# A change to a kernel

A Trainium2 kernel in raw Bass. Each change is traced through the code before it is run; then its result is given, and at the end why.

## The inputs

The reference program's inputs, by name, type and shape:

~~~text
x: float32 [2048, 128]
adj: float32 [2048, 2048]
L0_gnn_W: float32 [128, 128]
L0_gnn_a: float32 [64, 1]
L0_gnn_gamma: float32 [128]
L0_gnn_beta: float32 [128]
L0_ffn_Wq_pk: float32 [128, 1024]
L0_ffn_pk_keys: float32 [2, 128, 8, 64]
L0_ffn_Wq: float32 [128, 1024]
L0_ffn_keys_table: float32 [131072, 128]
L0_ffn_values_table: float32 [131072, 128]
L0_ffn_Wo: float32 [1024, 128]
L1_gnn_H_v: float32 [128, 1]
L1_ffn_router_w: float32 [32, 128]
L1_ffn_router_b: float32 [32]
L1_ffn_W1: float32 [32, 128, 32]
L1_ffn_b1: float32 [32, 32]
L1_ffn_W2: float32 [32, 32, 128]
L1_ffn_b2: float32 [32, 128]
~~~

## The kernel

This version passes the check below. Parts that the changes do not touch are left out, as marked.

~~~python
from contextlib import ExitStack
import concourse.bass as bass
from concourse import mybir
from concourse.alu_op_type import AluOpType as ALU
F32 = mybir.dt.float32
BF16 = mybir.dt.bfloat16
U32 = mybir.dt.uint32
I32 = mybir.dt.int32
ACT = mybir.ActivationFunctionType
AX = mybir.AxisListType.X
P = 128
EPS = 1e-5
HIDE = -1e30
ds = bass.ds
# ... lines 15 to 24 left out
def build_network(nc, x, adj, W, WT, a, gamma, beta, WqpkT, pkT, Wq, kv_table, Wo, Hv,
                  router_wT, router_b, W1, b1, W2, b2, out):
    N = x.shape[0]
    T = N // P
    GH, GD = 4, 32
    H, K = 8, 16
    E = router_wT.shape[1]
    EC = W1.shape[1] // P
    KEYS_PER_HEAD = kv_table.shape[0] // H
# ... lines 34 to 48 stand in the diff
        if first >= 0:
            for _ in range(rounds):
                chunks_before.append(chunks_before[-1] + H * len(chunk_widths(first, rounds)))
    x1_dram = nc.dram_tensor("x1_dram", [N, P], F32, kind="Internal").ap()
    x2_dram = nc.dram_tensor("x2_dram", [N, P], F32, kind="Internal").ap()
    with ExitStack() as ctx:
        def sb(name, shape, dt=F32):
            return ctx.enter_context(nc.sbuf_tensor(name, shape, dt))
        def sem(name):
            return ctx.enter_context(nc.semaphore(name))
        TILE_KV = 2 * H * P
        kv = sb("kv", [P, T, TILE_KV])
        last3 = kv[:, T - 3:T, :].rearrange("p t n -> p (t n)")
        h_all = last3[:, 0:N]
        masked_dst = last3[:, 2048:2048 + N]
        edge_hide = last3[:, 4096:5120].bitcast(BF16)[:, 0:N]
# ... lines 65 to 71 stand in the diff
        pt_sb = sb("pt_sb", [P, 2, 512])
# ... lines 73 to 79 stand in the diff
        cand = sb("cand", [P, 2, K * K])
        ident = sb("ident", [P, P])
        identb = sb("identb", [P, P], BF16)
        sel_head = sb("sel_head", [96, GH, P], BF16)
# ... lines 84 to 87 left out
        wo_pair = sb("wo_pair", [P, 2, P])
        qT = sb("qT", [P, 2, P])
        o_sb = sb("o_sb", [P, 2, P])
        y_acc = sb("y_acc", [P, P])
# ... lines 92 to 130 left out
        scores = sb("scores", [P, T])
# ... lines 132 to 136 left out
        oT_sb = qT
# ... lines 138 to 171 left out
        wide = ctx.enter_context(nc.psum_tensor("wide", [P, 2048], F32))
        turn = [ctx.enter_context(nc.psum_tensor(f"turn{i}", [P, 512], F32)) for i in range(2)]
        rowsum = ctx.enter_context(nc.psum_tensor("rowsum", [P, 512], F32))
        acc = ctx.enter_context(nc.psum_tensor("acc", [P, 512], F32))
        turnb = [t[:, :].bitcast(BF16) for t in turn]
        (c_mem, c_ln, c_x, c_w, c_pk, c_ab, c_ablock, c_adj, c_ident, c_wa_in, c_wa, c_wa_sb, c_mix, c_mix_sb, c_xn, c_xT,
         c_xT_sb, c_h, c_sd, c_h_sb, c_sd_sb, c_d3, c_d3_sb, c_hide, c_pool, c_zero) = [
            sem("start_" + n) for n in
            "mem ln x w pk ab ablock adj ident wa_in wa wa_sb mix mix_sb xn xT xT_sb h sd h_sb sd_sb d3 d3_sb hide pool zero".split()]
        dst_shown, dst_used, gat_logit, gat_exp, gat_turned, gat_copied, gat_summed, gat_out = [
            sem("gat_" + n) for n in "shown used logit exp turned copied summed out".split()]
        sims_made, sims_in, picks_done, top_ready, top_exp = [
# ... lines 184 to 190 stand in the diff
            y_used = [sem("att_" + n) for n in
# ... lines 192 to 198 stand in the diff
            moe_made, moe_relu, moe_out = [sem("moe_" + n) for n in
            "xn3 xn3T xn3Tin route hot turned in hid relu masked made relu2 out".split()]
# ... lines 201 to 206 stand in the diff
            return {
                "graph": t + 4 if has(4) else None,
                "pick": t + 3 if has(3) else None,
                "fetch": t + 1 if has(1) else None,
                "attend": t if has(0) else None,
                "widths": chunk_widths(first, rounds) if has(0) else None,
                "chunks": (chunks_before[first] + (H * len(chunk_widths(first, rounds))) * i) if has(0) else None,
# ... lines 214 to 216 left out
        def every_round(eng, body):
            for first, rounds in plan:
                if rounds == 1:
                    body(stages(first, rounds, 0))
                else:
                    with eng.Fori(0, rounds) as i:
                        body(stages(first, rounds, i))
        def tail_sync(sp):
            sp.wait_ge(sims_made, STEPS * T)
            sp.dma_start(w1_sb, W1).then_inc(t_w, 16)
            sp.dma_start(w2_sb, W2.rearrange("(c p) n -> p c n", p=P)).then_inc(t_w, 16)
# ... lines 228 to 246 stand in the diff
                               in_=sel_expert.rearrange("e c (q n) -> e c q n", q=4),
                               compare_op=ALU.not_equal, fill=1.0, base=0,
                               pattern=[[-4, EC], [-1, 4], [0, 32]], channel_multiplier=1).then_inc(t_sel, 1)
# ... lines 250 to 256 stand in the diff
                mm = pe.matmul(wide[:, t * P:(t + 1) * P], att_p[:, t * P:(t + 1) * P], ident[:, :],
                               start=True, stop=True)
            mm.then_inc(score_shown, 1)
            pe.wait_ge(score_in, 1)
            pe.wait_ge(t_w, 16 * 5)
            pe.wait_ge(t_sel, 1)
            with pe.Fori(0, T // 4) as u:
# ... lines 264 to 270 stand in the diff
                for j in range(4):
                    mm = pe.transpose(turn[0][:, j * P:(j + 1) * P], xn3[:, j, :], ident[:, :])
                mm.then_inc(xn3T_made, 1)
                pe.wait_ge(xn3T_in, u + 1)
                for j in range(4):
                    mm = pe.matmul(turn[1][:, j * E:(j + 1) * E], xn3T[:, j, :], rw_sb, start=True, stop=True)
                mm.then_inc(route_made, 1)
                pe.wait_ge(route_hot, u + 1)
                for j in range(4):
                    mm = pe.transpose(turn[0][0:E, j * P:(j + 1) * P], onehot[:, j, :], ident[:, :])
# ... lines 281 to 293 stand in the diff
                    for c in range(EC):
                        mm = pe.matmul(dst, hid[:, c, j * P:(j + 1) * P], w2_sb[:, c, :], start=False, stop=(c == EC - 1))
                mm.then_inc(moe_made, 1)
                pe.wait_ge(moe_relu, u + 1)
        def tail_scalar(act, copy_chunks):
            act.wait_ge(score_shown, 1)
            act.activation(score_b, wide[:, 0:N], ACT.Copy).then_inc(score_in, 1)
# ... lines 301 to 307 stand in the diff
                act.wait_ge(xn3T_made, u + 1)
                act.activation(xn3T, turn[0][:, :].rearrange("p (j n) -> p j n", j=4), ACT.Copy).then_inc(xn3T_in, 1)
                act.wait_ge(hot_turned, u + 1)
                act.activation(onehotT, turn[0][0:E, :], ACT.Copy)
                act.activation(onehotTb, turn[0][0:E, :], ACT.Copy).then_inc(hot_in, 1)
                for c in range(EC):
                    act.wait_ge(hid_made, EC * u + c + 1)
# ... lines 315 to 326 stand in the diff
               .then_inc(score_rows, 1)
            dve.wait_ge(score_in, 1)
            dve.wait_ge(t_w, 16 * 5)
            def mix_logits(u, j):
                b = j % 2
                dve.wait_ge(t_adj[b], 16 * (2 * u + j // 2 + 1))
                dve.tensor_tensor(logit[:, b, 0:N], adj_sb[:, b, 0:N], score_b, ALU.mult)
                dve.drain()
                dve.tensor_scalar(adj_sb[:, b, 0:N], adj_sb[:, b, 0:N], 0.0, HIDE, ALU.is_equal, ALU.mult)
                dve.drain()
                dve.tensor_tensor_reduce(logit[:, b, 0:N], logit[:, b, 0:N], adj_sb[:, b, 0:N], 1.0, -3e38, ALU.add,
# ... lines 338 to 340 left out
                dve.tensor_scalar(mix_nm[:, j:j + 1], mix_m[:, j:j + 1], -1.0, None, ALU.mult).then_inc(mix_logit, 1)
            def mix_out(u, j):
# ... lines 343 to 349 left out
                dve.scalar_tensor_tensor(x3[:, j, :], (acc, rowsum)[j % 2][:, 0:P], mix_r[:, j:j + 1], x2_in[:, j, :],
                                         ALU.mult, ALU.add).then_inc(x3_made, 1)
            with dve.Fori(0, T // 4) as u:
                mix_logits(u, 0)
                mix_logits(u, 1)
                dve.wait_ge(t_x2, 16 * (u + 1))
# ... lines 356 to 385 left out
                for c in range(EC):
                    dve.wait_ge(hid_relu, EC * u + c + 1)
                    dve.tensor_tensor(hid[:, c, :], hid[:, c, :], wide[:, 1024 + (c % 2) * 512:1536 + (c % 2) * 512],
                                      ALU.mult).then_inc(hid_masked, 1)
                dve.wait_ge(moe_relu, u + 1)
                dve.tensor_tensor(y_moe, y_moe, x3, ALU.add).then_inc(moe_out, 1)
# ... lines 392 to 394 left out
        def _(sp):
# ... lines 396 to 408 left out
            def one_round(st):
                g, t = st["graph"], st["attend"]
                if g is not None:
# ... lines 412 to 420 stand in the diff
                        after(sp, q_made, n)
                        sp.dma_start(wq_pair[:, :], Wq[:, ds(s * 2 * P, 2 * P)]).then_inc(wq_in, 16)
                        after(sp, y_made, n)
# ... lines 424 to 432 stand in the diff
                    sp.dma_start(x2_dram[ds(t * P, P), :], y_acc[:, :]).then_inc(x2_out, 16)
            every_round(sp, one_round)
            tail_sync(sp)
        @block.gpsimd
        def _(pool):
# ... lines 438 to 441 left out
            pool.memset(sel_head[:, :, :], 0.0)
            pool.iota(iota_i[:, :], [[KEYS_PER_HEAD, H], [0, K]], base=0, channel_multiplier=0).then_inc(c_pool, 1)
# ... lines 444 to 465 left out
            pool.affine_select(out=sel_head[:, :, :], in_=sel_head[:, :, :], compare_op=ALU.not_equal, fill=1.0,
# ... lines 467 to 470 left out
            def one_round(st):
                r = st["fetch"]
                if r is None:
                    return
                wait_alone(pool, idx_ready, r + 1)
# ... lines 476 to 488 stand in the diff
                                    bass.IndirectOffsetOnAxis(idx_now[:, half, slot * GROUP + k:slot * GROUP + k + 1], 0),
                                ).then_inc(row_in[slot], 16)
            every_round(pool, one_round)
# ... lines 492 to 498 stand in the diff
                               pkT_sb[:, c * P:(c + 1) * P], start=True, stop=True)
            mm.then_inc(c_mix, 1)
            pe.wait_ge(c_wa_in, 16)
            pe.wait_ge(c_ablock, 1)
            pe.matmul(acc[:, 0:2 * GH], wt_sb[:, :], a_block[:, :], start=True, stop=True).then_inc(c_wa, 1)
# ... lines 504 to 506 left out
            for t in range(T):
                mm = pe.transpose(wide[:, t * P:(t + 1) * P], x_all[:, t, :], ident[:, :])
            mm.then_inc(c_xT, 1)
            pe.wait_ge(c_xT_sb, 1)
            pe.wait_ge(c_wa_sb, 1)
            for t in range(T):
                mm = pe.matmul(acc[:, t * 8:t * 8 + 8], xnT_all[:, t * P:(t + 1) * P], wa[:, :], start=True, stop=True)
            mm.then_inc(c_sd, 1)
            pe.wait_ge(c_w, 16)
            for t in range(T):
                mm = pe.matmul(wide[:, t * P:(t + 1) * P], xnT_all[:, t * P:(t + 1) * P], gat_w[:, :],
                               start=True, stop=True)
            mm.then_inc(c_h, 1)
            pe.wait_ge(c_sd_sb, 1)
            for t in range(T):
                nat = (dst_nat if t < 8 else dst_nat2)[:, (t % 8) * 96:(t % 8) * 96 + 96]
                mm = pe.transpose(turnb[t // 8][0:96, (t % 8) * P:(t % 8 + 1) * P], nat, identb[:, :])
            mm.then_inc(c_d3, 1)
            pe.wait_ge(c_d3_sb, 1)
# ... lines 526 to 540 stand in the diff
                    for b in range(widths[q]):
                        col = (4 * q + b) * P
                        mm = pe.transpose(turn[q % 2][:, b * P:(b + 1) * P], probs[:, col:col + P], ident[:, :])
                    mm.then_inc(turned, 1)
                turns(0)
                for q in range(len(widths)):
                    if q + 1 < len(widths):
                        turns(q + 1)
                    pe.wait_ge(copied, count + q + 1)
                    for b in range(widths[q]):
                        mm = pe.matmul(dst, pt_sb[:, q % 2, b * P:(b + 1) * P], rhs(4 * q + b),
                                       start=(q + b == 0), stop=(q == len(widths) - 1 and b == widths[q] - 1))
                return mm
# ... lines 554 to 581 stand in the diff
                                               start=True, stop=True)
# ... lines 583 to 626 stand in the diff
                    wait_alone(pe, k_kept, t + 1)
                    wait_alone(pe, v_kept, t + 1)
                with pe.Fori(0, STEPS) as s:
# ... lines 630 to 641 stand in the diff
                if g is not None:
                    pe.wait_ge(xn1_made, g + 1)
                    pe.transpose(turn[0][:, 0:P], xn_tmp[:, :], ident[:, :]).then_inc(xn1T_made, 1)
# ... lines 645 to 653 left out
        def _(act):
            act.wait_ge(c_mix, 1)
            act.activation(mix_keys[:, :], wide[:, :], ACT.Copy).then_inc(c_mix_sb, 1)
            act.wait_ge(c_xT, 1)
            act.activation(xnT_all, wide[:, 0:N], ACT.Copy).then_inc(c_xT_sb, 1)
            act.wait_ge(c_h, 1)
            act.activation(h_all, wide[:, 0:N], ACT.Copy).then_inc(c_h_sb, 1)
            act.wait_ge(c_d3, 1)
            for i in range(T // 8):
                last = act.activation(dst3[:, i * 1024:(i + 1) * 1024], turnb[i][0:96, :], ACT.Copy)
# ... lines 664 to 685 stand in the diff
                        m = STEPS * k + s
                        act.wait_ge(sims_made, m + 1)
# ... lines 688 to 719 stand in the diff
                                       ACT.Copy).then_inc(oT_in, 1)
                with act.Fori(0, STEPS) as s:
                    step(s)
                if r is not None:
                    if isinstance(r, int) and r == 0:
                        act.wait_ge(c_zero, 1)
                    act.wait_ge(v_turned, r + 1)
                    act.activation(kv[:, ds(r, 1), H * P:2 * H * P], wide[:, 0:H * P].rearrange("p (o n) -> p o n", o=1),
                                   ACT.Copy).then_inc(v_kept, 1)
# ... lines 729 to 734 left out
            tail_scalar(act, copy_chunks)
        @block.vector
        def _(dve):
            def inverse_root(var, n):
                v, y, q, z = (rs[:, i, 0:n] for i in range(4))
                dve.tensor_scalar(v, var, EPS, None, ALU.add)
                dve.drain()
                dve.tensor_scalar(rs_i[:, 0, 0:n], v.bitcast(I32), 1, None, ALU.logical_shift_right)
# ... lines 743 to 756 stand in the diff
                dve.bn_stats(stats[:, 0, :], src)
                dve.drain()
# ... lines 759 to 761 left out
                return dve.tensor_scalar(dst, src, moments[:, 0, 0:1], y, ALU.subtract, ALU.mult)
# ... lines 763 to 783 left out
            dve.tensor_copy(wa[:, :], acc[:, 0:2 * GH]).then_inc(c_wa_sb, 1)
# ... lines 785 to 803 left out
            dve.sem_inc(c_sd_sb, 1)
            dve.wait_ge(c_mem, 64)
            dve.wait_ge(c_d3, 1)
            def weight_block(n):
                w = wT[:, :, :].rearrange("p b n -> p (b n)")[:, ds((n * TOK) % (2 * P), TOK)]
                dve.tensor_tensor(w_block[:, ds(n % 2, 1), :, :].rearrange("p o t h -> p (o t) h"),
                                  w.rearrange("p (t o) -> p t o", o=1).to_broadcast([P, TOK, H]),
                                  row_head[:, :].rearrange("p (o h) -> p o h", o=1).to_broadcast([P, TOK, H]),
                                  ALU.mult).then_inc(wblock_ready, 1)
            def graph_logits(g, s):
                m = STEPS * g + s
                dve.tensor_copy(src_now[:, :], src_dst[:, ds(g, 1), ds(s, 1)].rearrange("p a b -> p (a b)"))
                wait_alone(dve, dst_shown, m + 1)
                if not isinstance(m, int) or m > 0:
                    wait_alone(dve, gat_summed, m)
                dve.tensor_tensor_reduce(masked_dst, wide[:, 0:N], edge_hide, 1.0, -3e38, ALU.add, ALU.max,
                                         gs[:, 0:1]).then_inc(dst_used, 1)
# ... lines 821 to 827 left out
                for c in range(N // 512):
                    part = masked_dst[:, c * 512:(c + 1) * 512]
                    dve.tensor_scalar(scratch[:, :], part, src_now[:, :], 0.0, ALU.add, ALU.max)
                    dve.drain()
                    last = dve.scalar_tensor_tensor(part, scratch[:, :], 4.0, part, ALU.mult, ALU.add)
                    dve.drain()
                last.then_inc(gat_logit, 1)
            def graph_head_out(g, s):
                m = STEPS * g + s
# ... lines 837 to 843 stand in the diff
                width = sum(st["widths"]) * P
                wait_alone(dve, s_made, 2 * (STEPS * st["attend"] + s) + e + 1)
                if st["whole"]:
                    part, mask = wide[:, width - 512:width], mask_wide[:, ds((3 - st["i"]) * P, 512)]
                else:
                    part, mask = wide[:, width - P:width], mask_wide[:, 384:512]
                dve.tensor_tensor(part, part, mask, ALU.add)
                dve.drain()
                dve.reduce_max(att_m[:, e:e + 1], wide[:, 0:width], AX)
                dve.drain()
                dve.tensor_scalar(att_nm[:, e:e + 1], att_m[:, e:e + 1], -1.0, None, ALU.mult).then_inc(s_max, 1)
            def pick_keys(k, s):
                wait_alone(dve, sims_in, STEPS * k + s + 1)
                sides = [(e, p) for e in range(2) for p in range(2)]
                left = lambda e, p: scratch[:, (2 * e + p) * P:(2 * e + p + 1) * P]
                for e, p in sides:
                    dve.max(best[:, e, p, 0:8], sims[:, 2 * e + p, :])
                dve.drain()
                for e, p in sides:
                    dve.match_replace(left(e, p), best[:, e, p, 0:8], sims[:, 2 * e + p, :], -3e38)
                for e, p in sides:
                    dve.max_index(place[:, e, p, 0:8], best[:, e, p, 0:8], sims[:, 2 * e + p, :])
                dve.drain()
                for e, p in sides:
                    dve.max(best[:, e, p, 8:16], left(e, p))
                dve.drain()
                for e, p in sides:
                    dve.max_index(place[:, e, p, 8:16], best[:, e, p, 8:16], left(e, p))
                for e in range(2):
                    dve.tensor_tensor(
                        cand[:, e, :].rearrange("p (i j) -> p i j", j=K),
                        best[:, e, 0, :].rearrange("p (i o) -> p i o", o=1).to_broadcast([P, K, K]),
                        best[:, e, 1, :].rearrange("p (o j) -> p o j", o=1).to_broadcast([P, K, K]), ALU.add)
                dve.drain()
                dve.tensor_copy(placef[:, :, :, :], place[:, :, :, :])
            def pick_pairs(k, s):
                rest = lambda e: sims[:, 2 * e:2 * e + 2, :].rearrange("p a n -> p (a n)")
                for e in range(2):
                    dve.max(top[:, e, 0:8], cand[:, e, :])
                dve.drain()
                for e in range(2):
                    dve.match_replace(rest(e), top[:, e, 0:8], cand[:, e, :], -3e38)
                for e in range(2):
                    dve.max_index(pos[:, e, 0:8], top[:, e, 0:8], cand[:, e, :])
                dve.drain()
                for e in range(2):
                    dve.max(top[:, e, 8:16], rest(e))
                dve.drain()
                for e in range(2):
                    last = dve.max_index(pos[:, e, 8:16], top[:, e, 8:16], rest(e))
                last.then_inc(picks_done, 1)
# ... lines 895 to 900 stand in the diff
                for side, (where, key) in enumerate(((pos_hi, key0), (pos_lo, key1))):
                    hit = scratch[:, :].rearrange("p (n j) -> p n j", j=K)
                    dve.tensor_tensor(
                        hit, where[:, :, :].rearrange("p e (n o) -> p (e n) o", o=1).to_broadcast([P, 2 * K, K]),
                        iota16[:, :].rearrange("p (o j) -> p o j", o=1).to_broadcast([P, 2 * K, K]), ALU.is_equal)
                    dve.drain()
                    hit4 = scratch[:, :].rearrange("p (e n j) -> p e n j", e=2, j=K)
                    dve.tensor_tensor(
                        hit4, hit4,
                        placef[:, :, side, :].rearrange("p e (o j) -> p e o j", o=1).to_broadcast([P, 2, K, K]),
                        ALU.mult)
                    dve.drain()
                    dve.reduce_sum(key[:, :, :].rearrange("p e n -> p (e n)"), hit, AX)
                    dve.drain()
                dve.scalar_tensor_tensor(code_tile[:, ds(s * 2 * K, 2 * K)],
                                         key1[:, :, :].rearrange("p e n -> p (e n)"), float(P),
                                         key0[:, :, :].rearrange("p e n -> p (e n)"), ALU.mult, ALU.add)
            def pick_weights(k, s):
                dve.wait_ge(top_exp, STEPS * k + s + 1)
# ... lines 920 to 923 left out
                dve.tensor_tensor(w_tile[:, ds(s * 2 * K, 2 * K)].rearrange("p (e n) -> p e n", e=2), top_e[:, :, :],
                                  top_s[:, 1, :].rearrange("p (e o) -> p e o", o=1).to_broadcast([P, 2, K]), ALU.mult)
            def one_round(st):
                g, k, r, t = st["graph"], st["pick"], st["fetch"], st["attend"]
                if isinstance(r, int) and r == 0:
                    dve.drain()
                    weight_block(0)
                def step(s):
                    if g is not None:
# ... lines 933 to 951 stand in the diff
                        dve.wait_ge(p_made, 2 * n + 2)
                        dve.reciprocal(att_r[:, :], att_sum[:, :])
                        dve.drain()
                        dve.wait_ge(o_made, n + 1)
                        for e in range(2):
# ... lines 957 to 965 stand in the diff
                if k is not None:
                    dve.drain()
                    dve.tensor_tensor(code_tile[:, :], code_tile[:, :], head_base[:, :], ALU.add).then_inc(codes_ready, 1)
                if g is not None:
# ... lines 970 to 972 left out
                    dve.tensor_tensor(ln_tmp[:, :], ln_tmp[:, :], gamma_b[:, :], ALU.mult)
# ... lines 974 to 977 left out
                    dve.tensor_tensor(x1[:, :], ln_tmp[:, :], xn_tmp[:, :], ALU.add).then_inc(x1_made, 1)
# ... lines 979 to 986 left out
                if r is not None:
# ... lines 988 to 990 left out
                    dve.tensor_copy(kv[:, ds(r, 1), 0:H * P], stage[:, 0, :, :].rearrange("p (o h) n -> p o (h n)", o=1))\
                       .then_inc(k_kept, 1)
                if t is not None:
                    dve.sem_inc(x2_made, 1)
# ... lines 995 to 999 left out
                    dve.reduce_sum(scores[:, ds(t, 1)], ln_tmp[:, :], AX).then_inc(xn2_made, 1)
# ... lines 1001 to 1006 left out
def kernel(x, adj, L0_gnn_W, L0_gnn_a, L0_gnn_gamma, L0_gnn_beta, L0_ffn_Wq_pk, L0_ffn_pk_keys, L0_ffn_Wq,
# ... lines 1008 to 1014 left out
    E, _, hidden = L1_ffn_W1.shape
# ... lines 1016 to 1038 left out
~~~

## The check

Each version is built for the chip and then run in the instruction-level simulator with its race detector on. The run must end, and the outputs must be finite and agree with the reference within bounds. A version can fail by a data race, a semaphore race, a deadlock, NaN or inf, wrong values, a read of memory that it has not written, or a refusal by the build. The simulator fills memory that was never written with NaN and refuses most reads of bytes that still belong to an earlier tile. The race detector takes semaphore waits and drains, with what follows from them, as order. Queue order serves between TensorE's matmuls and transposes, except in the row-tile case below; on another engine it does not order a compute instruction's write after an earlier compute instruction's read, whatever the distance. It also counts as data races, when nothing orders them, two engines on one PSUM bank and 32-partition quadrant, reads included; two matmuls from different row tiles of one tiling mode into one bank and quadrant; and two Pool instructions in which different Q7 cores both read or both write the same 16 partitions, the cores being counted from each operand's start partition. A wait on an engine's compute instruction covers its earlier compute instructions. Most reads of SBUF or PSUM bytes last written under another tensor's name are refused, padding included.

## Change 1, to the kernel above

~~~diff
--- before.py
+++ after.py
@@ -34,15 +34,20 @@
     ROW = kv_table.shape[1]
     STEPS = 4
     TOK = P // STEPS
-    GROUP = 8
+    GROUP = 4
     GROUPS = TOK // GROUP
+    SLOTS = 4
+    PAIRS = GROUPS // 2
     SLOPE = 0.2
     plan = plan_rounds(T)
+    starts_at = {}
+    def at(sem, n):
+        return n + starts_at.get(sem.name, 0)
     def after(eng, sem, n):
         if not isinstance(n, int) or n > 0:
-            eng.wait_ge(sem, n)
+            eng.wait_ge(sem, at(sem, n))
     def wait_alone(eng, sem, n):
-        eng.wait_ge(sem, n)
+        eng.wait_ge(sem, at(sem, n))
         eng.sem_inc(passed, 1)
     chunks_before = [0]
     for first, rounds in plan:
@@ -65,7 +70,7 @@
         dst3 = last3[0:96, 5120:6144].bitcast(BF16)[:, 0:N]
         xnT_all = kv[:, T - 4, 0:N]
         stage = sb("stage", [P, 2, H, P])
-        ring = sb("ring", [P, 2, GROUP, ROW])
+        ring = sb("ring", [P, SLOTS, GROUP, ROW])
         mix_keys = sb("mix_keys", [P, 2048])
         xn1T = sb("xn1T", [P, T, P])
         att_p = sb("att_p", [P, max(N, 2048)])
@@ -73,7 +78,7 @@
         mask_wide = sb("mask_wide", [P, 896], BF16)
         wT = sb("wT", [P, 2, P])
         idxT = sb("idxT", [P, 2, P], U32)
-        idx_now = sb("idx_now", [P, 2, 2 * GROUP], U32)
+        idx_now = sb("idx_now", [P, 2, SLOTS * GROUP], U32)
         w_block = sb("w_block", [P, 2, TOK, H])
         sims = sb("sims", [P, 4, P])
         scratch = sb("scratch", [P, 512])
@@ -184,7 +189,7 @@
             sem("pick_" + n) for n in "made in done top exp".split()]
         codes_ready, codes_turned, idx_ready, idx_copied, idx_staged = [
             sem("code_" + n) for n in "ready turned idx copied staged".split()]
-        row_in = [sem(f"row_in{i}") for i in range(2)]
+        row_in = [sem(f"row_in{i}") for i in range(SLOTS)]
         rows_used, rows_out, wblock_ready = [sem("rows_" + n) for n in "used out wblock".split()]
         v_turned, v_kept, k_kept = [sem("kv_" + n) for n in "vturned vkept kkept".split()]
         wq_in, wo_in, q_made, q_in, s_made, s_max, p_made, p_turned, p_copied, o_made, o_in, oT_made, oT_in, y_made, \
@@ -192,7 +197,8 @@
                       "wqin woin qmade qin smade smax p turned copied omade oin oTmade oTin ymade yused".split()]
         xt_in, adj_in, hide_ready, x1_made, x1_out, xn1_made, xn1T_made, xn1T_in = [
             sem("mid_" + n) for n in "xt adj hide x1 x1out xn1 xn1T xn1Tin".split()]
-        t_w, t_sel, t_x2, t_adj0, t_adj1, t_out = [sem("last_" + n) for n in "w sel x2 adj0 adj1 out".split()]
+        t_w, t_sel, t_x2, t_adj0, t_adj1, t_out, y_free = [
+            sem("last_" + n) for n in "w sel x2 adj0 adj1 out yfree".split()]
         score_rows, score_shown, score_in, mix_logit, mix_exp, mix_turned, mix_copied, mix_summed, x3_made = [
             sem("mix_" + n) for n in "rows shown in logit exp turned copied summed x3".split()]
         xn3_made, xn3T_made, xn3T_in, route_made, route_hot, hot_turned, hot_in, hid_made, hid_relu, hid_masked, \
@@ -201,6 +207,10 @@
         t_adj = [t_adj0, t_adj1]
         passed = sem("passed")
         x1_back, x2_made, x2_out, xn2_made = [sem("end_" + n) for n in "x1back x2 x2out xn2".split()]
+        starts = [(rows_used, 2 * SLOTS), (rows_out, 1), (mix_logit, 2), (x3_made, 2), (hid_masked, 2)] + [
+            (free_, 1) for free_ in (x1_made, x2_out, xn2_made, q_made, y_made, gat_summed, y_used, gat_out, o_in,
+                                     picks_done, p_turned, k_kept, x1_out, idx_copied, y_free)]
+        starts_at.update({free_.name: n for free_, n in starts})
         def stages(first, rounds, i):
             t = first + i
             has = lambda off: 0 <= first + off and first + rounds - 1 + off < T
@@ -228,19 +238,19 @@
             sp.wait_ge(codes_turned, T)
             sp.dma_start(rw_sb, router_wT).then_inc(t_w, 16)
             sp.dma_start(rb_sb, router_b.partition_broadcast(P)).then_inc(t_w, 16)
-            sp.wait_ge(x1_made, T)
+            sp.wait_ge(x1_made, at(x1_made, T))
             sp.dma_start(b2_sb, b2).then_inc(t_w, 16)
-            sp.wait_ge(xn2_made, T)
-            sp.wait_ge(x2_out, 16 * T)
+            sp.wait_ge(xn2_made, at(xn2_made, T))
+            sp.wait_ge(x2_out, at(x2_out, 16 * T))
             with sp.Fori(0, T // 4) as u:
-                sp.wait_ge(x3_made, 2 + 4 * u)
+                sp.wait_ge(x3_made, at(x3_made, 4 * u))
                 sp.dma_start(x2_in, x2_dram.rearrange("(t p) d -> p t d", p=P)[:, ds(4 * u, 4), :]).then_inc(t_x2, 16)
                 for j in range(4):
                     i = 4 * u + j
-                    sp.wait_ge(mix_logit, 2 + i - 1)
+                    sp.wait_ge(mix_logit, at(mix_logit, i - 1))
                     sp.dma_start(adj_sb[:, j % 2, 0:N], adj[ds(i * P, P), :]).then_inc(t_adj[j % 2], 16)
         def tail_pool(pool):
-            pool.wait_ge(picks_done, STEPS * T)
+            pool.wait_ge(picks_done, at(picks_done, STEPS * T))
             pool.memset(sel_expert, 0.0).then_inc(c_pool, 1)
             pool.wait_ge(c_pool, 4)
             pool.affine_select(out=sel_expert.rearrange("e c (q n) -> e c q n", q=4),
@@ -250,7 +260,8 @@
             with pool.Fori(0, T // 4) as u:
                 pool.wait_ge(moe_out, u + 1)
                 pool.dma_start(out.rearrange("(t p) d -> p t d", p=P)[:, ds(4 * u, 4), :], y_moe).then_inc(t_out, 16)
-            pool.wait_ge(t_out, 16 * (T // 4))
+                pool.wait_ge(t_out, 16 * (u + 1))
+                pool.sem_inc(y_free, 1)
         def tail_tensor(pe, turn_and_sum):
             pe.wait_ge(score_rows, 1)
             for t in range(T):
@@ -264,7 +275,7 @@
                 for j in range(4):
                     i = 4 * u + j
                     pe.wait_ge(mix_exp, i + 1)
-                    pe.wait_ge(x3_made, 2 + i - 1)
+                    pe.wait_ge(x3_made, at(x3_made, i - 1))
                     turn_and_sum(logit[:, j % 2, :], [4] * (N // 512), mix_turned, mix_copied, i * (N // 512),
                                  lambda b: xn1T[:, b, :], (acc, rowsum)[j % 2][:, 0:P]).then_inc(mix_summed, 1)
                 pe.wait_ge(xn3_made, u + 1)
@@ -281,13 +292,13 @@
                 mm.then_inc(hot_turned, 1)
                 pe.wait_ge(hot_in, u + 1)
                 for c in range(EC):
-                    pe.wait_ge(hid_masked, 2 + EC * u + c - 1)
+                    pe.wait_ge(hid_masked, at(hid_masked, EC * u + c - 1))
                     b = c % 2
                     pe.matmul(wide[:, b * 512:(b + 1) * 512], w1_sb[:, c * P:(c + 1) * P],
                               xn3T.rearrange("p j n -> p (j n)"), start=True, stop=True)
                     pe.matmul(wide[:, 1024 + b * 512:1536 + b * 512], sel_expert[:, c, :], onehotTb,
                               start=True, stop=True).then_inc(hid_made, 1)
-                pe.wait_ge(hid_masked, 2 + EC * (u + 1))
+                pe.wait_ge(hid_masked, at(hid_masked, EC * (u + 1)))
                 for j in range(4):
                     dst = turn[1][:, j * P:(j + 1) * P]
                     pe.matmul(dst, onehotT[:, j * P:(j + 1) * P], b2_sb, start=True, stop=False)
@@ -301,7 +312,7 @@
             with act.Fori(0, T // 4) as u:
                 for j in range(4):
                     i = 4 * u + j
-                    act.wait_ge(mix_logit, 2 + i + 1)
+                    act.wait_ge(mix_logit, at(mix_logit, i + 1))
                     act.activation(logit[:, j % 2, 0:N], logit[:, j % 2, 0:N], ACT.Exp, bias=mix_nm[:, j:j + 1],
                                    accum_out=mix_sum[:, j:j + 1]).then_inc(mix_exp, 1)
                     copy_chunks([4] * (N // 512), mix_turned, mix_copied, i * (N // 512))
@@ -315,12 +326,9 @@
                     act.activation(hid[:, c, :], wide[:, (c % 2) * 512:(c % 2 + 1) * 512], ACT.Relu,
                                    bias=b1_sb[:, c:c + 1]).then_inc(hid_relu, 1)
                 act.wait_ge(moe_made, u + 1)
-                act.wait_ge(t_out, 16 * u)
+                act.wait_ge(y_free, at(y_free, u))
                 act.activation(y_moe, turn[1][:, :].rearrange("p (j n) -> p j n", j=4), ACT.Relu).then_inc(moe_relu, 1)
         def tail_vector(dve, inverse_root):
-            dve.sem_inc(mix_logit, 2)
-            dve.sem_inc(x3_made, 2)
-            dve.sem_inc(hid_masked, 2)
             dve.drain()
             dve.tensor_copy(att_p[:, 0:N].rearrange("p (t n) -> p t n", n=P),
                             scores[:, :].rearrange("p (t o) -> p t o", o=1).to_broadcast([P, T, P]))\
@@ -412,9 +420,10 @@
                     after(sp, x1_made, g)
                     sp.dma_start(xt[:, :], x[ds(g * P, P), :]).then_inc(xt_in, 16)
                 if t is not None:
-                    after(sp, x2_out, 16 * t)
+                    if not isinstance(t, int) or t > 0:
+                        wait_alone(sp, x2_out, 16 * t)
                     after(sp, xn2_made, t)
-                    sp.wait_ge(x1_out, 16 * (t + 1))
+                    sp.wait_ge(x1_out, at(x1_out, 16 * (t + 1)))
                     sp.dma_start(y_acc[:, :], x1_dram[ds(t * P, P), :]).then_inc(x1_back, 16)
                     with sp.Fori(0, STEPS) as s:
                         n = STEPS * t + s
@@ -424,9 +433,9 @@
                         sp.dma_start(wo_pair[:, :, :], Wo.rearrange("(h p) d -> p h d", p=P)[:, ds(2 * s, 2), :])\
                           .then_inc(wo_in, 16)
                 if g is not None:
-                    sp.wait_ge(gat_summed, STEPS * (g + 1))
+                    sp.wait_ge(gat_summed, at(gat_summed, STEPS * (g + 1)))
                     sp.dma_start(masked_dst, adj[ds((g + 1) % T * P, P), :]).then_inc(adj_in, 16)
-                    sp.wait_ge(x1_made, g + 1)
+                    sp.wait_ge(x1_made, at(x1_made, g + 1))
                     sp.dma_start(x1_dram[ds(g * P, P), :], x1[:, :]).then_inc(x1_out, 16)
                 if t is not None:
                     sp.wait_ge(x2_made, t + 1)
@@ -476,13 +485,13 @@
                 with pool.Fori(0, STEPS) as s:
                     n = STEPS * r + s
                     for half in range(2):
-                        pool.wait_ge(rows_used, 2 + GROUPS * n - 2 + 2 * half)
+                        pool.wait_ge(rows_used, at(rows_used, GROUPS * n + (half - 1) * SLOTS))
                         pool.tensor_copy(idx_now[:, half, :],
-                                         idxT[:, ds(r % 2, 1), ds(s * TOK + half * 2 * GROUP, 2 * GROUP)])\
+                                         idxT[:, ds(r % 2, 1), ds(s * TOK + half * SLOTS * GROUP, SLOTS * GROUP)])\
                             .then_inc(idx_copied, 1)
-                        pool.wait_ge(idx_copied, 2 * n + half + 1)
-                        for slot in range(2):
-                            wait_alone(pool, rows_used, 2 + GROUPS * n + 2 * half + slot - 1)
+                        pool.wait_ge(idx_copied, at(idx_copied, 2 * n + half + 1))
+                        for slot in range(SLOTS):
+                            wait_alone(pool, rows_used, GROUPS * n + (half - 1) * SLOTS + slot + 1)
                             for k in range(GROUP):
                                 pool.indirect_dma_start(
                                     ring[:, slot, k, :], None, kv_table,
@@ -492,7 +501,8 @@
             tail_pool(pool)
         @block.tensor
         def _(pe):
-            pe.sem_inc(rows_used, 2)
+            for sem_, n in starts:
+                pe.sem_inc(sem_, n)
             pe.wait_ge(c_pk, 32)
             for c in range(2 * H):
                 mm = pe.matmul(wide[:, c * P:(c + 1) * P], wqpkT_sb[:, c * P:(c + 1) * P],
@@ -526,15 +536,15 @@
             pe.wait_ge(c_h_sb, 1)
             def fetch_group(r, s, j):
                 n = STEPS * r + s
-                pe.wait_ge(row_in[j % 2], 16 * GROUP * (2 * n + j // 2 + 1))
+                pe.wait_ge(row_in[j % SLOTS], 16 * GROUP * (GROUPS // SLOTS * n + j // SLOTS + 1))
                 pe.wait_ge(wblock_ready, n + 1)
-                after(pe, rows_out, GROUPS * n + j)
+                if j % 2 == 0:
+                    pe.wait_ge(rows_out, at(rows_out, PAIRS * n + j // 2))
                 for k in range(GROUP):
                     for part in range(2):
-                        mm = pe.matmul(rowsum[:, part * 64 + k * H:part * 64 + (k + 1) * H],
-                                       ring[:, j % 2, k, part * P:(part + 1) * P],
-                                       w_block[:, ds(s % 2, 1), j * GROUP + k, :],
-                                       start=True, stop=True)
+                        col = (part * 2 + j % 2) * GROUP * H + k * H
+                        mm = pe.matmul(rowsum[:, col:col + H], ring[:, j % SLOTS, k, part * P:(part + 1) * P],
+                                       w_block[:, ds(s % 2, 1), j * GROUP + k, :], start=True, stop=True)
                 mm.then_inc(rows_used, 1)
             def turn_and_sum(probs, widths, turned, copied, count, rhs, dst):
                 def turns(q):
@@ -554,28 +564,31 @@
             def one_round(st):
                 g, k, r, t = st["graph"], st["pick"], st["fetch"], st["attend"]
                 def step(s):
-                    if r is not None:
-                        fetch_group(r, s, 0)
+                    def fetch(*groups):
+                        if r is not None:
+                            for j in groups:
+                                fetch_group(r, s, j)
+                    if g is not None:
+                        m = STEPS * g + s
+                        for c in range(N // 512):
+                            mm = pe.matmul(wide[:, c * 512:(c + 1) * 512], sel_head[:, ds(s, 1), :],
+                                           dst3[:, c * 512:(c + 1) * 512], start=True, stop=True)
+                        mm.then_inc(dst_shown, 1)
                     if t is not None:
                         n = STEPS * t + s
-                        after(pe, y_used, n)
                         pe.wait_ge(wq_in, 16 * (n + 1))
                         for e in range(2):
                             mm = pe.matmul(turn[0][:, e * P:(e + 1) * P], wq_pair[:, e * P:(e + 1) * P],
                                            xn1T[:, ds(t, 1), :], start=True, stop=True)
                         mm.then_inc(q_made, 1)
-                    if g is not None:
-                        for c in range(N // 512):
-                            mm = pe.matmul(wide[:, c * 512:(c + 1) * 512], sel_head[:, ds(s, 1), :],
-                                           dst3[:, c * 512:(c + 1) * 512], start=True, stop=True)
-                        mm.then_inc(dst_shown, 1)
                     if k is not None:
                         pe.matmul(turn[1][:, :], xT_pick[:, :], mix_keys[:, ds(s * 512, 512)],
                                   start=True, stop=True).then_inc(sims_made, 1)
-                    if t is not None:
-                        width = sum(st["widths"]) * P
+                    fetch(0, 1)
+                    if t is not None:
                         keys = lambda e, q, w: kv[:, 4 * q:4 * q + w, ds((2 * s + e) * P, P)]
                         values = lambda e: (lambda b: kv[:, b, ds((2 * s + e) * P + H * P, P)])
+                        chunks = st["chunks"] + 2 * len(st["widths"]) * s
                         def s_rows(e):
                             for q, w in enumerate(st["widths"]):
                                 mm = pe.matmul(wide[:, q * 512:q * 512 + w * P], qT[:, e, :], keys(e, q, w),
@@ -583,44 +596,40 @@
                             mm.then_inc(s_made, 1)
                         pe.wait_ge(q_in, n + 1)
                         if g is not None:
-                            pe.wait_ge(dst_used, STEPS * g + s + 1)
+                            pe.wait_ge(dst_used, m + 1)
                         s_rows(0)
                     if k is not None:
                         pe.wait_ge(sims_in, STEPS * k + s + 1)
+                    fetch(2, 3)
+                    if t is not None:
+                        after(pe, y_used, n)
                     if g is not None:
-                        m = STEPS * g + s
                         pe.wait_ge(gat_exp, m + 1)
                         after(pe, gat_out, m)
                         turn_and_sum(masked_dst, [4] * (N // 512), gat_turned, gat_copied, m * (N // 512),
                                      lambda b: h_all[:, ds(s * GD + b * P, GD)],
                                      acc[:, 256:256 + GD]).then_inc(gat_summed, 1)
-                    if r is not None:
-                        fetch_group(r, s, 1)
-                    if t is not None:
-                        chunks = st["chunks"] + 2 * len(st["widths"]) * s
+                    fetch(4, 5)
+                    if t is not None:
                         pe.wait_ge(p_made, 2 * n + 1)
                         s_rows(1)
                         if g is not None:
-                            pe.wait_ge(gat_out, m + 1)
-                        after(pe, o_in, n)
+                            pe.wait_ge(gat_out, at(gat_out, m + 1))
                         turn_and_sum(att_p, st["widths"], p_turned, p_copied, chunks, values(0), acc[:, 0:P])
-                    if r is not None:
-                        fetch_group(r, s, 2)
+                    fetch(6, 7)
                     if t is not None:
                         pe.wait_ge(p_made, 2 * n + 2)
                         turn_and_sum(att_p, st["widths"], p_turned, p_copied, chunks + len(st["widths"]), values(1),
                                      acc[:, P:2 * P]).then_inc(o_made, 1)
-                    if r is not None:
-                        fetch_group(r, s, 3)
-                    if t is not None:
-                        pe.wait_ge(o_in, n + 1)
+                    if t is not None:
+                        pe.wait_ge(o_in, at(o_in, n + 1))
                         for e in range(2):
                             mm = pe.transpose(turn[0][:, e * P:(e + 1) * P], o_sb[:, e, :], ident[:, :])
                         mm.then_inc(oT_made, 1)
                         pe.wait_ge(oT_in, n + 1)
                         pe.wait_ge(wo_in, 16 * (n + 1))
                         for e in range(2):
-                            mm = pe.matmul(turn[1][:, 0:P], oT_sb[:, e, :], wo_pair[:, e, :],
+                            mm = pe.matmul(acc[:, 384:512], oT_sb[:, e, :], wo_pair[:, e, :],
                                            start=(e == 0), stop=(e == 1))
                         mm.then_inc(y_made, 1)
                 if t is not None:
@@ -630,12 +639,10 @@
                     step(s)
                 if k is not None:
                     pe.wait_ge(codes_ready, k + 1)
-                    if t is not None:
-                        pe.wait_ge(y_used, STEPS * (t + 1))
                     pe.transpose(turn[1][:, 0:P], w_tile[:, :], ident[:, :])
                     pe.transpose(turn[1][:, P:2 * P], code_tile[:, :], ident[:, :]).then_inc(codes_turned, 1)
                 if r is not None:
-                    pe.wait_ge(rows_out, STEPS * GROUPS * (r + 1))
+                    pe.wait_ge(rows_out, at(rows_out, STEPS * PAIRS * (r + 1)))
                     for h in range(H):
                         mm = pe.transpose(wide[:, h * P:(h + 1) * P], stage[:, 1, h, :], ident[:, :])
                     mm.then_inc(v_turned, 1)
@@ -664,22 +671,23 @@
             last.then_inc(c_d3_sb, 1)
             def copy_chunks(widths, turned, copied, count):
                 for q, w in enumerate(widths):
-                    act.wait_ge(turned, count + q + 1)
+                    act.wait_ge(turned, at(turned, count + q + 1))
                     act.activation(pt_sb[:, q % 2, 0:w * P], turn[q % 2][:, 0:w * P], ACT.Copy).then_inc(copied, 1)
-            def fetch_out(r, s, j):
-                act.wait_ge(rows_used, 2 + GROUPS * (STEPS * r + s) + j + 1)
+            def fetch_out(r, s, pair):
+                act.wait_ge(rows_used, at(rows_used, GROUPS * (STEPS * r + s) + 2 * pair + 2))
                 after(act, k_kept, r)
-                act.activation(
-                    stage[:, :, :, ds(s * TOK + j * GROUP, GROUP)],
-                    rowsum[:, 0:P].rearrange("p (v k h) -> p v h k", v=2, h=H), ACT.Copy).then_inc(rows_out, 1)
+                act.activation(stage[:, :, :, ds(s * TOK + pair * 2 * GROUP, 2 * GROUP)],
+                               rowsum[:, 0:4 * GROUP * H].rearrange("p (v k h) -> p v h k", v=2, h=H),
+                               ACT.Copy).then_inc(rows_out, 1)
             def one_round(st):
                 g, k, r, t = st["graph"], st["pick"], st["fetch"], st["attend"]
                 def step(s):
-                    if r is not None:
-                        fetch_out(r, s, 0)
+                    def fetch(pair):
+                        if r is not None:
+                            fetch_out(r, s, pair)
                     if t is not None:
                         n = STEPS * t + s
-                        act.wait_ge(q_made, n + 1)
+                        act.wait_ge(q_made, at(q_made, n + 1))
                         act.activation(qT[:, :, :], turn[0][:, 0:2 * P].rearrange("p (e n) -> p e n", e=2), ACT.Copy,
                                        scale=float(P) ** -0.5).then_inc(q_in, 1)
                     if k is not None:
@@ -688,32 +696,34 @@
                         after(act, picks_done, m)
                         act.activation(sims[:, :, :], turn[1][:, :].rearrange("p (c n) -> p c n", c=4), ACT.Copy)\
                            .then_inc(sims_in, 1)
+                    fetch(0)
                     if g is not None:
                         m = STEPS * g + s
                         act.wait_ge(gat_logit, m + 1)
                         act.activation(masked_dst, masked_dst, ACT.Exp, bias=gs[:, 4:5], scale=SLOPE,
                                        accum_out=gat_sum[:, :]).then_inc(gat_exp, 1)
+                    fetch(1)
+                    if g is not None:
                         copy_chunks([4] * (N // 512), gat_turned, gat_copied, m * (N // 512))
-                    if r is not None:
-                        fetch_out(r, s, 1)
                     if t is not None:
                         width = sum(st["widths"]) * P
                         chunks = st["chunks"] + 2 * len(st["widths"]) * s
-                        for e in range(2):
+                        def exps(e):
                             act.wait_ge(s_max, 2 * n + e + 1)
                             after(act, p_turned, chunks + e * len(st["widths"]))
                             act.activation(att_p[:, 0:width], wide[:, 0:width], ACT.Exp, bias=att_nm[:, e:e + 1],
                                            accum_out=att_sum[:, e:e + 1]).then_inc(p_made, 1)
-                            copy_chunks(st["widths"], p_turned, p_copied, chunks + e * len(st["widths"]))
-                            if e == 0 and r is not None:
-                                fetch_out(r, s, 2)
-                    elif r is not None:
-                        fetch_out(r, s, 2)
+                        exps(0)
+                    fetch(2)
                     if k is not None:
                         act.wait_ge(top_ready, STEPS * k + s + 1)
                         act.activation(top_e[:, :, :], top_d[:, :, :], ACT.Exp).then_inc(top_exp, 1)
-                    if r is not None:
-                        fetch_out(r, s, 3)
+                    if t is not None:
+                        copy_chunks(st["widths"], p_turned, p_copied, chunks)
+                        exps(1)
+                    fetch(3)
+                    if t is not None:
+                        copy_chunks(st["widths"], p_turned, p_copied, chunks + len(st["widths"]))
                     if t is not None:
                         act.wait_ge(oT_made, n + 1)
                         act.activation(oT_sb[:, :, :], turn[0][:, 0:2 * P].rearrange("p (e n) -> p e n", e=2),
@@ -743,14 +753,12 @@
                 dve.drain()
                 dve.tensor_scalar(y.bitcast(I32), rs_i[:, 0, 0:n], -1.0, float(0x5F3759DF), ALU.mult, ALU.add)
                 dve.drain()
-                for _ in range(4):
+                for _ in range(3):
                     dve.tensor_tensor(q, y, y, ALU.mult)
                     dve.drain()
-                    dve.tensor_tensor(z, q, v, ALU.mult)
-                    dve.drain()
-                    dve.tensor_scalar(q, z, -0.5, 1.5, ALU.mult, ALU.add)
-                    dve.drain()
-                    dve.tensor_tensor(y, y, q, ALU.mult)
+                    dve.scalar_tensor_tensor(z, q, -0.5, v, ALU.mult, ALU.mult)
+                    dve.drain()
+                    dve.scalar_tensor_tensor(y, z, 1.5, y, ALU.add, ALU.mult)
                     dve.drain()
                 return y
             def norm(dst, src):
@@ -837,7 +845,7 @@
                 dve.wait_ge(gat_exp, m + 1)
                 dve.reciprocal(gs[:, 5:6], gat_sum[:, :])
                 dve.drain()
-                dve.wait_ge(gat_summed, m + 1)
+                dve.wait_ge(gat_summed, at(gat_summed, m + 1))
                 dve.tensor_scalar(g_out[:, ds(s * GD, GD)], acc[:, 256:256 + GD], gs[:, 5:6], None, ALU.mult)\
                    .then_inc(gat_out, 1)
             def row_max(st, s, e):
@@ -895,6 +903,7 @@
                 dve.tensor_tensor(top_d[:, :, :], top[:, :, :], top[:, :, 0:1].to_broadcast([P, 2, K]),
                                   ALU.subtract).then_inc(top_ready, 1)
                 dve.drain()
+            def pick_rows(k, s):
                 dve.tensor_scalar(pos_hi[:, :, :], pos[:, :, :], 4, None, ALU.logical_shift_right)
                 dve.tensor_scalar(pos_lo[:, :, :], pos[:, :, :], K - 1, None, ALU.bitwise_and)
                 dve.drain()
@@ -933,19 +942,20 @@
                         graph_logits(g, s)
                     if t is not None:
                         row_max(st, s, 0)
+                    if k is not None:
+                        pick_keys(k, s)
                     if g is not None:
                         graph_head_out(g, s)
                     if k is not None:
-                        pick_keys(k, s)
+                        pick_pairs(k, s)
                     if t is not None:
                         row_max(st, s, 1)
-                    if k is not None:
-                        pick_pairs(k, s)
                     if r is not None:
                         n = STEPS * r + s
-                        dve.wait_ge(rows_used, 2 + GROUPS * n)
+                        dve.wait_ge(rows_used, at(rows_used, GROUPS * n))
                         weight_block(n + 1)
                     if k is not None:
+                        pick_rows(k, s)
                         pick_weights(k, s)
                     if t is not None:
                         n = STEPS * t + s
@@ -957,9 +967,9 @@
                             last = dve.tensor_scalar(o_sb[:, e, :], acc[:, e * P:(e + 1) * P], att_r[:, e:e + 1], None,
                                                      ALU.mult)
                         last.then_inc(o_in, 1)
-                        dve.wait_ge(y_made, n + 1)
+                        dve.wait_ge(y_made, at(y_made, n + 1))
                         dve.wait_ge(x1_back, 16 * (t + 1))
-                        dve.tensor_tensor(y_acc[:, :], y_acc[:, :], turn[1][:, 0:P], ALU.add).then_inc(y_used, 1)
+                        dve.tensor_tensor(y_acc[:, :], y_acc[:, :], acc[:, 384:512], ALU.add).then_inc(y_used, 1)
                         dve.drain()
                 with dve.Fori(0, STEPS) as s:
                     step(s)
~~~

### Trace

1. The diff in order.
 - GROUP 8→4, so GROUPS=8, SLOTS=4, PAIRS=4. `starts_at`, `at`, `after` and `wait_alone` add a start credit.
 - `ring`, `idx_now` and `row_in` go to four slots.
 - New semaphore `y_free`; the `starts` list is added.
 - Tail SP/Pool/PE/ACT waits go through `at`. The end wait on `t_out` moves into Pool's loop. ACT waits `y_free`. Three DVE `sem_inc` calls go.
 - SP round waits (`x2_out`, `x1_out`, `gat_summed`, `x1_made`) are altered.
 - Pool fetch has four slots per half. PE gives all credits at its start.
 - PE `fetch_group` writes `rowsum` in pairs. The PE step is reordered; y moves from `turn[1]` to `acc[:, 384:512]`; the `y_used` wait moves and one goes; an `o_in` wait goes.
 - ACT `fetch_out` goes per pair, and its step is reordered.
 - `inverse_root` has three fused iterations.
 - DVE's step is reordered, `pick_rows` is split off, and y is read from `acc`.

2. Credits: does any wait meet a wrong increment? `for sem_, n in starts: pe.sem_inc(sem_, n)` runs before PE's first matmul. Other engines add to these semaphores only after PE results: `gat_out` after `gat_summed`, `rows_out` after `rows_used`, `mix_logit` after `score_in`, `k_kept` after `rows_out` work. `idx_copied` is the suspect, since `rows_used` is credited earlier in the list than it. Pool first passes `wait_alone(pool, idx_ready, r + 1)`, and indices come from PE's `codes_turned`, which follows the whole list. So the credit is ordered before Pool's own increment.

3. DMA semaphores `x1_out` and `x2_out` now start at 1. The Trainium skill's DMA page advises a dedicated semaphore that is 0 at first use and waits in multiples of 16, because partial counts mislead. Here wait t is 16t+1, which needs the credit and 16t full DMA counts. `x2_out` DMAs are one at a time, as SP waits before reloading `y_acc`. For `x1_out`, SP waits for 16(t+1)+1 while tile t+4 is current. The pacing of the `x1` DMAs sits in left-out lines. The offset itself loses no count, because PE's 1 is always in.

4. Does a printed wait on a credited semaphore lack `at`? `copy_chunks` uses `at(turned, ...)`, so `p_turned` gets 1 and the uncredited ones 0. `q_made`, `y_made`, `o_in`, `gat_summed`, `rows_used`, `rows_out`, `hid_masked`, `mix_logit`, `x3_made`, `picks_done` and `xn2_made` all go through `at`, `after` or `wait_alone`. None printed is missed.

5. Pool ring. n=0, half 0: wait 0-4+8=4; slot 0 waits 5, slot 3 waits 8, all met by the credit. Half 1: the copy waits 8, and slot 0 waits 9, one group consumed. n=1, half 0: the copy waits 12, so groups 0..3 of n=0 are done, which used `idx_now[:,0]`. Slot 3 then waits 16: groups up to 7 done. Last trip n=4T-1 has the same form. `row_in[j%4]` waits 64·(2n+j//4+1): n=0, j=0 gives 64 and j=4 gives 128, four DMAs of 16 each time. The index slice is s·32+half·16, 16 wide, ending at 128. Sizes stay 4·4=2·8.

6. `rowsum`: `col=(part*2+j%2)*32+k*8`, at most 120+8=128. ACT's view `(v k h)` over 128 gives v stride 64 and k=8 tokens, so even group then odd, going to `stage` columns s·32+pair·8. PE waits 1+4n+j//2 at even j, so the previous pair's read is over. ACT waits 8+8n+2·pair+2, both groups made. PE and ACT never share the bank then. End wait 1+16(r+1) matches 4 steps of 4 pairs.

7. `w_block`: DVE at step n waits 8+8n, all groups of n-1 read, before overwriting half (n+1)%2. That closes.

8. `acc` now carries the graph sum, o and y. Question: does PE write the bank while DVE reads y? PE issues `after(pe, y_used, n)` before the first `acc` write of step n, whether g is None or not. For n=0 with s a register it waits 1, the credit. Is o still read when y is written? `pe.wait_ge(o_in, at(o_in, n + 1))` precedes y, and this also replaces the removed `after(pe, o_in, n)` for step n+1. The graph read closes with `gat_out` at m+1 before o, or `after(pe, gat_out, m)` without t. y's start flag clears bits over the bank, as the Trainium skill's PSUM page says, but every earlier group there has stopped. The tail's first `acc` write follows `score_rows` from DVE, issued after the last y read.

9. `turn` banks. q writes `turn[0]` earlier now: the previous read is ACT's oT copy, waited by `oT_in`. Sims write `turn[1]`: previous ACT chunk copies were all waited through `copied`, or `sims_in` came earlier. The removed `y_used` before the `w_tile` transposes guarded a read of `turn[1]` that no longer exists. The readers of the code and xn1 transposes are in left-out lines.

10. `wide`. `dst_shown` at step start follows `p_made` 2n+2 of the last step, or `gat_exp` where t is None. Across rounds, `v_kept` t+1 is waited before the step loop. `s_rows(0)` waits `dst_used`; `s_rows(1)` waits `p_made` 2n+1. All closed.

11. Deadlock, middle step with all four parts. PE: dst, q, sims, groups 0-1, wait `q_in`/`dst_used`, rows 0, groups 2-3 need pair 0 out. ACT: q, sims, pair 0, so PE proceeds. ACT then needs `gat_logit`, which DVE makes from dst. ACT reads pair 1 (PE has made it), then copies graph chunks. PE groups 4-5 need pair 1 out: given. `exps(0)` needs DVE `row_max(0)`, from rows 0. PE rows 1; `gat_out` follows DVE's `pick_keys`. ACT reads pair 2, then waits `top_ready`, which DVE gives right after `graph_head_out`, without PE. Copies p0; `exps(1)` needs `row_max(1)` after rows 1, already issued. PE groups 6-7 precede its wait on `p_made`; ACT pair 3 follows. No cycle. With t None, pair 2 follows the graph copies on both sides; it closes as well.

12. DVE moves. `pick_pairs` reads `cand`, drained in `pick_keys`; `rest` overwrites `sims` after drained reads. `pos` is drained before `pick_rows`, and `placef` and `scratch` have drains before reuse. `top_e` is rewritten only after the next `top_ready`, behind drains. ACT's m is reset under `if g` before the chunk counts.

13. `inverse_root`: z=(q·-0.5)·v, y=(z+1.5)·y, Newton's step, with drains between. Start error near 3.4% falls to about 2e-3, 5e-6, then rounding level. Accuracy holds.

14. Tail: early credits let SP start `x2_in` and `adj_sb` without DVE's tail increments. `xn2_made` T and `x2_out` 16T still gate them, and they cover DVE's work and, through `y_made`, PE's. Buffer aliases are left out. `y_free`: ACT waits 1+u, and Pool adds one after each `t_out`, so `y_moe` is not overwritten in flight.

15. Weighing: no printed line gives a fault. The riskiest access is y in the shared `acc` bank, closed by `after(pe, y_used, n)` and the `o_in` wait. Residual risk lies in left-out waits and in the mixed DMA semaphores. The forecast is a pass.

Verdict before the run: it passes the check (chance of passing: 80 in 100).

### Result

The version passed the check.

## Why change 1 passed

A near version failed with a data race:

~~~text
RaceCondition: Single-core race (core 0)
READ(scores) without proper synchronization with prior op WRITE(scores) which is DVE instruction #5711, but this READ is only synchronized with DVE instructions through #5710.
Prior Instruction I-11839 : DVE TensorReduce out=[dt.float32@scores_set+15:[[16, 128], [1, 1]]] in=[dt.float32@scratch_set:[[512, 128], [1, 128]]] op=AluOpType.add axis=AxisListType.X  update:S[end_xn2]++1
Current Instruction I-11840 : DVE TensorCopy out=[dt.float32@att_p_set:[[2048, 128], [1, 2048]]] in=[dt.float32@scores_set:[[16, 128], [1, 16], [0, 128]]]  update:S[mix_rows]++1
~~~

From that version to this one:

~~~diff
--- before.py
+++ after.py
@@ -198,5 +198,6 @@
         xt_in, adj_in, hide_ready, x1_made, x1_out, xn1_made, xn1T_made, xn1T_in = [
             sem("mid_" + n) for n in "xt adj hide x1 x1out xn1 xn1T xn1Tin".split()]
-        t_w, t_sel, t_x2, t_adj0, t_adj1, t_out = [sem("last_" + n) for n in "w sel x2 adj0 adj1 out".split()]
+        t_w, t_sel, t_x2, t_adj0, t_adj1, t_out, y_free = [
+            sem("last_" + n) for n in "w sel x2 adj0 adj1 out yfree".split()]
         score_rows, score_shown, score_in, mix_logit, mix_exp, mix_turned, mix_copied, mix_summed, x3_made = [
             sem("mix_" + n) for n in "rows shown in logit exp turned copied summed x3".split()]
@@ -209,5 +210,5 @@
         starts = [(rows_used, 2 * SLOTS), (rows_out, 1), (mix_logit, 2), (x3_made, 2), (hid_masked, 2)] + [
             (free_, 1) for free_ in (x1_made, x2_out, xn2_made, q_made, y_made, gat_summed, y_used, gat_out, o_in,
-                                     picks_done, p_turned, k_kept, x1_out, idx_copied, t_out)]
+                                     picks_done, p_turned, k_kept, x1_out, idx_copied, y_free)]
         starts_at.update({free_.name: n for free_, n in starts})
         def stages(first, rounds, i):
@@ -260,5 +261,6 @@
                 pool.wait_ge(moe_out, u + 1)
                 pool.dma_start(out.rearrange("(t p) d -> p t d", p=P)[:, ds(4 * u, 4), :], y_moe).then_inc(t_out, 16)
-            pool.wait_ge(t_out, at(t_out, 16 * (T // 4)))
+                pool.wait_ge(t_out, 16 * (u + 1))
+                pool.sem_inc(y_free, 1)
         def tail_tensor(pe, turn_and_sum):
             pe.wait_ge(score_rows, 1)
@@ -325,7 +327,8 @@
                                    bias=b1_sb[:, c:c + 1]).then_inc(hid_relu, 1)
                 act.wait_ge(moe_made, u + 1)
-                act.wait_ge(t_out, at(t_out, 16 * u))
+                act.wait_ge(y_free, at(y_free, u))
                 act.activation(y_moe, turn[1][:, :].rearrange("p (j n) -> p j n", j=4), ACT.Relu).then_inc(moe_relu, 1)
         def tail_vector(dve, inverse_root):
+            dve.drain()
             dve.tensor_copy(att_p[:, 0:N].rearrange("p (t n) -> p t n", n=P),
                             scores[:, :].rearrange("p (t o) -> p t o", o=1).to_broadcast([P, T, P]))\
~~~

The weakest place is the entry to the tail on DVE. The last round ends with `dve.reduce_sum(scores[:, ds(t, 1)], ln_tmp[:, :], AX).then_inc(xn2_made, 1)`, and `tail_vector` opens by copying the whole of `scores` into `att_p`. Both run on DVE, and the check takes waits and drains as order, so the `dve.drain()` in front of that `tensor_copy` is what makes the read legal. Change 1 removes the three `sem_inc` calls just above it and leaves the drain standing.

The near version lacks that drain. Its message names the pair: I-11839, the TensorReduce writing `scores` at +15 (the last column), and I-11840, the TensorCopy, synchronized with DVE only through #5710 while the write is #5711. The rule comes from the message and the stated check. The Trainium skill's Vector engine page agrees that on trn2 a same-engine read after write with nothing between can return stale data.

The other differing lines give the output DMAs an uncredited `t_out` and pass Pool's later `sem_inc` through `y_free`. The message does not concern them; whether the credited `t_out` alone would have failed is not run. The new `acc` sharing is closed by `after(pe, y_used, n)` and the `o_in` wait.

The trace in hindsight. The forecast was right. Steps 5 to 8 and 11 carried it: ring credits, `rowsum` pairs, the `acc` bank and the stage order. Recounting gives the same 4, 8, 9, 12 and 16, the same column end of 128 and the same `rows_out` targets. The gap is an omission: step 14 treats the tail's credits and never tests the DVE read of `scores` after `reduce_sum`, so the kept `dve.drain()` goes unnamed, and step 15 ranks `acc` as riskiest. Steps 3, 9 and 14 leave pacing, readers and aliases to left-out lines. The pass settles those doubts for the simulator only.

To carry over. When a change removes instructions at a boundary between two phases on the Vector engine, check that a drain or wait still stands between the last write of the first phase and the first read of the next.
